# A change to a kernel

A Trainium2 kernel in raw Bass. Each change is traced through the code before it is run; then its result is given, and at the end why.

## The inputs

From the reference program:

~~~python
kernel_name = 'mk_perceiver_d2_seqx_r4_fcc7f2'
~~~

The reference program's inputs, by name, type and shape:

~~~text
x: float32 [32, 64, 256]
ctx_1024: float32 [32, 256, 256]
itok_BxS_0_511: int32 [32, 64]
fside_SxS2_0: float32 [64, 256]
L0_xattn_w_kv_comp: float32 [256, 64]
L0_xattn_w_q_down: float32 [256, 96]
L0_xattn_w_q_up: float32 [96, 1024]
L0_xattn_w_q_rope: float32 [96, 1024]
L0_xattn_w_k_up: float32 [64, 1024]
L0_xattn_w_k_rope: float32 [64, 64]
L0_xattn_w_v_up: float32 [64, 1024]
L0_xattn_w_out: float32 [1024, 256]
L0_attn_W_in: float32 [1024, 256]
L0_attn_conv_w: float32 [512, 4]
L0_attn_conv_b: float32 [512]
L0_attn_W_x: float32 [96, 512]
L0_attn_W_dt: float32 [512, 64]
L0_attn_b_dt: float32 [512]
L0_attn_A_log: float32 [512, 16]
L0_attn_Dp: float32 [512]
L0_attn_W_out: float32 [256, 512]
L0_ffn_gate_w: float32 [64, 256]
L0_ffn_gate_b: float32 [64]
L0_ffn_w1: float32 [64, 176, 256]
L0_ffn_w2: float32 [64, 256, 176]
L0_ffn_w3: float32 [64, 176, 256]
L0_ffn_ws1: float32 [352, 256]
L0_ffn_ws2: float32 [256, 352]
L0_ffn_ws3: float32 [352, 256]
L1_xattn_Wq: float32 [16, 256, 16]
L1_xattn_bq: float32 [16, 16]
L1_xattn_Wk: float32 [16, 256, 16]
L1_xattn_bk: float32 [16, 16]
L1_xattn_Wv: float32 [16, 256, 16]
L1_xattn_bv: float32 [16, 16]
L1_xattn_Wo: float32 [256, 256]
L1_xattn_bo: float32 [256]
L1_attn_Wq: float32 [256, 256]
L1_attn_Wk: float32 [256, 256]
L1_attn_Wv: float32 [256, 256]
L1_attn_Wo: float32 [256, 256]
L1_ffn_w_router: float32 [256, 64]
L1_ffn_b_router: float32 [64]
L1_ffn_we_gate: float32 [64, 256, 128]
L1_ffn_we_up: float32 [64, 256, 128]
L1_ffn_we_down: float32 [64, 128, 256]
L1_ffn_ws_gate: float32 [256, 128]
L1_ffn_ws_up: float32 [256, 128]
L1_ffn_ws_down: float32 [128, 256]
~~~

## The kernel

This version passes the check below. Parts that the changes do not touch are left out, as marked.

~~~python
from contextlib import ExitStack
import numpy as np
import concourse.bass as bass
from concourse import mybir
F32 = mybir.dt.float32
I32 = mybir.dt.int32
U32 = mybir.dt.uint32
BF16 = mybir.dt.bfloat16
F16 = mybir.dt.float16
ALU = mybir.AluOpType
ACT = mybir.ActivationFunctionType
AX_X = mybir.AxisListType.X
P = 128
B, S, D = 32, 64, 256
SK = 256
T = B * S
NT = T // P
KD = D // P
H = 16
LN_EPS = 1e-5
NEG = -1.0e30
HD, KVC, QC, RD = 64, 64, 96, 64
LOOK = 3
KROWS = B * SK
DI, NST, DTR, KC = 512, 16, 64, 4
NCH = DI // P
GT = 512
NG = T // GT
E = 64
# ... lines 30 to 37 left out
HK = 16
class Stage:
    def __init__(self, nc, name):
        self.nc, self.name, self.ctx, self.sems = nc, name, ExitStack(), {}
    def sb(self, name, shape, dt=F32):
        return self.ctx.enter_context(self.nc.sbuf_tensor(f"{self.name}_{name}", shape, dt))
    def ps(self, name, shape):
        return self.ctx.enter_context(self.nc.psum_tensor(f"{self.name}_{name}", shape, F32))
    def sem(self, name, u=0):
        if (name, u) not in self.sems:
            self.sems[name, u] = self.nc.alloc_semaphore(f"{self.name}_{name}{u}")
        return self.sems[name, u]
def bc(ap, shape):
    return ap.broadcast_to(shape)
class RowStats:
    def __init__(self, st, e):
        self.st, self.e = st, e
        self.stats = st.sb("stats", [P, NT, 6])
        self.mean = st.sb("mean", [P, NT])
        self.rstd = st.sb("rstd", [P, NT])
        self.tmp = st.sb("lntmp", [P, 2, NT])
        self.bias = st.sb("lnbias", [P, NT])
    def vector_stats(self, v):
        st, X = self.st, self.e["X"]
# ... lines 62 to 65 left out
        v.tensor_tensor(self.tmp[:, 0, :], s[:, :, 1], s[:, :, 4], ALU.add).then_inc(st.sem("ln"), 1)
        v.tensor_tensor(self.tmp[:, 1, :], s[:, :, 1], s[:, :, 4], ALU.subtract).then_inc(st.sem("ln"), 1)
        v.tensor_tensor(self.rstd[:, :], s[:, :, 2], s[:, :, 5], ALU.add).then_inc(st.sem("ln"), 1)
        v.wait_ge(st.sem("ln"), 3)
        v.tensor_scalar(self.mean[:, :], self.tmp[:, 0, :], 0.5, None, ALU.mult).then_inc(st.sem("ln"), 1)
        v.scalar_tensor_tensor(self.tmp[:, 1, :], self.tmp[:, 1, :], 0.25, self.tmp[:, 1, :],
                               ALU.mult, ALU.mult).then_inc(st.sem("ln"), 1)
        v.tensor_scalar(self.rstd[:, :], self.rstd[:, :], 1.0 / D, LN_EPS, ALU.mult, ALU.add).then_inc(st.sem("ln"), 1)
        v.wait_ge(st.sem("ln"), 6)
# ... lines 75 to 78 left out
    def scalar_std(self, a):
        st = self.st
        a.wait_ge(st.sem("ln_var"), 1)
        a.activation(self.tmp[:, 1, :], self.tmp[:, 0, :], ACT.Sqrt).then_inc(st.sem("ln_std"), 1)
    def vector_bias(self, v):
        v.scalar_tensor_tensor(self.bias[:, :], self.mean[:, :], -1.0, self.rstd[:, :], ALU.mult, ALU.mult).then_inc(self.st.sem("ln_bias"), 1)
class LayerNorm(RowStats):
    def __init__(self, st, e, other=None):
        RowStats.__init__(self, st, e)
        self.xs = st.sb("xs", [P, 2, D])
        self.psT = st.ps("psT", [P, 512])
        self.shared = other is None
        self.banks = [self.psT, self.psT if other is None else other]
    def vector_tile(self, v, p, u):
        st, X, t = self.st, self.e["X"], 2 * p + u
        v.wait_ge(st.sem("xs_free", u), p)
        v.tensor_scalar(self.xs[:, u, :], X[:, t, :], self.mean[:, bass.ds(t, 1)],
                        self.rstd[:, bass.ds(t, 1)], ALU.subtract, ALU.mult).then_inc(st.sem("xs_ready", u), 1)
    def tensor_tile(self, pe, p, u):
        st = self.st
# ... lines 99 to 106 left out
    def scalar_tile(self, a, p, u, out):
        st = self.st
        a.wait_ge(st.sem("xs_free", u), p + 1)
        carry_waits(a, st.sem("passed_act"))
        a.activation(out, self.banks[u][:, 0:D].rearrange("p (k n) -> p k n", k=KD), ACT.Copy).then_inc(st.sem("xnT_ready", u), 1)
def pipelined(eng, front, back, n=NT // 2):
# ... lines 113 to 121 left out
def in_steps(eng, parts, n, R, order=None):
    lag = len(parts) - 1
    assert n > lag // R
    def step(p, j, begun=lag + 1, over=0):
        for i in order or range(lag + 1):
            a = j + lag - i
            if parts[i] and over <= i < begun:
                parts[i](p + a // R, a % R)
    for j in range(-lag, 0):
        step(0, j, begun=lag + j + 1)
# ... lines 132 to 137 left out
def carry_waits(eng, passed):
    eng.sem_inc(passed, 1)
def stage_mla(nc, e, d):
    st = Stage(nc, "a")
    sb, ps, sem = st.sb, st.ps, st.sem
    X, ident = e["X"], e["ident"]
# ... lines 144 to 150 left out
        wk = sb("wk", [P, KD, W2])
        wq = sb("wq", [QC, H, W2])
        wo = sb("wo", [P, H // 2, D])
# ... lines 154 to 156 left out
        rows = sb("rows", [P, 2, NT])
# ... lines 158 to 163 left out
        tab = sb("tab", [P, 2, 4, W2])
        ra = sb("ra", [P, 2, 2, 4, RD])
        mrow = sb("mrow", [1, 2, 2, W2])
        ln = LayerNorm(st, e)
        xts = sb("xts", [P, 2, KD, P])
# ... lines 169 to 175 left out
        mx = sb("mx", [P, 2, 4, H])
        ol = sb("ol", [P, 2, 3, H, KVC])
        oT = sb("oT", [P, 2, 8, P])
# ... lines 179 to 185 left out
        LOADS = [(kcompT[:, :], d["kcompT"]), (krope[:, :], d["krope"]), (qup[:, :, :], d["qup"]),
                 (kup[:, :, :], d["kup"]), (vup[:, :, :], d["vup"]), (wout[:, :, :], d["wout"]),
                 (wqd[:, :, :], d["wqd"]), (wk[:, :, 0:KVC], d["kcomp"]), (wq[:, :, KVC:W2], d["qrope"]),
                 (cosk[:, :, :], d["cosk"]), (sink[:, :, :], d["sink"]), (cosq[:, :], d["cosq"]),
                 (sinq[:, :], d["sinq"]), (segi[:, :], d["seg"]), (rows[:, :, :], d["rows"]),
                 (meanw[:, :], d["meanw"])]
        W_ALL = 16 * len(LOADS)
# ... lines 193 to 199 left out
                    sp.dma_start(dst, src).then_inc(sem("weights"), 16)
# ... lines 201 to 203 left out
                        sp.dma_start(c[:, u], ctx_v[2 * p + u]).then_inc(sem("ctx", u), 16)
            @block.tensor
            def _(pe):
                pe.wait_ge(sem("weights"), W_ALL)
# ... lines 208 to 226 left out
                    pe.wait_ge(sem("ctx", u), 16 * (p + 1))
                    pe.wait_ge(sem("rope", u), p)
# ... lines 229 to 235 left out
                    pe.wait_ge(sem("rope", u), p + 1)
# ... lines 237 to 273 left out
                        g.wait_ge(sem("rope", u), p + 1)
# ... lines 275 to 282 left out
                v.wait_ge(sem("weights"), W_ALL)
# ... lines 284 to 314 left out
                        v.tensor_tensor(ra[:, u, 0], kr, cosk[:, :, :], ALU.mult).then_inc(sem("ra", u), 1)
                        v.tensor_tensor(ra[:, u, 1, :, 0:hf], kr[:, :, hf:RD], sink[:, :, 0:hf], ALU.mult).then_inc(sem("ra", u), 1)
                        v.tensor_tensor(ra[:, u, 1, :, hf:RD], kr[:, :, 0:hf], sink[:, :, hf:RD], ALU.mult).then_inc(sem("ra", u), 1)
                        v.wait_ge(sem("ra", u), 3 * p + 3)
                        v.tensor_tensor(tab[:, u, :, KVC:W2], ra[:, u, 0], ra[:, u, 1], ALU.add).then_inc(sem("rope", u), 1)
# ... lines 320 to 323 left out
            def _(sp):
                sp.wait_ge(sem("cleared"), 1)
                for n in range(NCL):
                    sp.dma_start(y_clear[n], clear[:, :]).then_inc(sem("y_clear"), 16)
                sp.wait_ge(sem("y_clear"), 16 * NCL)
# ... lines 329 to 334 left out
                    carry_waits(g, sem("passed_pool"))
# ... lines 336 to 340 left out
                    g.wait_ge(sem("probs", u), p + 1)
# ... lines 342 to 365 left out
                    mm.then_inc(sem("q_done"), 1)
# ... lines 367 to 369 left out
                    pe.wait_ge(sem("oT"), t)
# ... lines 371 to 376 left out
                    pe.wait_ge(sem("oT"), t + 1)
                    pe.wait_ge(sem("x_added"), t)
                    for n in range(8):
                        mm = pe.matmul(aux[:, 0:D], oT[:, u, n, :], wo[:, n, :], start=(n == 0), stop=(n == 7))
                    mm.then_inc(sem("y_done"), 1)
# ... lines 382 to 390 left out
                    a.wait_ge(sem("q_done"), t + 1)
                    a.wait_ge(sem("scores", u), p)
                    a.activation(q[:, u].rearrange("p h c -> p (h c)"), psk[:, :, :].rearrange("p n c -> p (n c)"), ACT.Copy).then_inc(sem("q", u), 1)
                def exps(p, u):
                    a.wait_ge(sem("shifted", u), p + 1)
                    a.activation(sc[:, u, :, 0:LOOK], sc[:, u, :, 0:LOOK], ACT.Exp).then_inc(sem("exp", u), 1)
                def turned(p, u):
                    a.wait_ge(sem("ol_free", u), p + 1)
                    a.activation(oT[:, u].rearrange("p n c -> p (n c)"), psm[:, :, :].rearrange("p n c -> p (n c)"), ACT.Copy).then_inc(sem("oT"), 1)
# ... lines 400 to 414 left out
                    v.tensor_tensor(kk, kra[:, u, 0], kra[:, u, 1], ALU.add).then_inc(sem("kr", u), 1)
                    v.wait_ge(sem("kr", u), p + 1)
# ... lines 417 to 426 left out
                                           ALU.mult, ALU.add).then_inc(sem("scores", u), 1)
                    v.wait_ge(sem("scores", u), p + 1)
                    v.tensor_reduce(mx[:, u, 0, :], s3, AX_X, ALU.max).then_inc(sem("smax", u), 1)
                    v.wait_ge(sem("smax", u), p + 1)
                    v.tensor_tensor(s3, s3, bc(mx[:, u, 0, :, None], [P, H, LOOK]), ALU.subtract).then_inc(sem("shifted", u), 1)
                    v.wait_ge(sem("exp", u), p + 1)
# ... lines 433 to 436 left out
                    v.tensor_tensor(s3, s3, bc(mx[:, u, 2, :, None], [P, H, LOOK]), ALU.mult).then_inc(sem("probs", u), 1)
                def added(p, u):
                    t = 2 * p + u
                    v.wait_ge(sem("y_done"), t + 1)
                    v.tensor_tensor(X[:, bass.ds(t, 1), :].rearrange("p o d -> p (o d)"), X[:, bass.ds(t, 1), :].rearrange("p o d -> p (o d)"),
                                    aux[:, 0:D], ALU.add).then_inc(sem("x_added"), 1)
                in_steps(v, [front, scores, None, added], NT // 2, 2)
def stage_mamba(nc, e, d):
# ... lines 445 to 447 left out
    NB, CQ = GT // S, 2
    NQ = NST // CQ
    NU = NQ * NCH
# ... lines 451 to 741 left out
                def added(g, t):
                    s = reader_takes(v, "O", g, t)
                    v.tensor_tensor(X[:, 4 * g + t, :], X[:, 4 * g + t, :], psw[:, s, 0:D], ALU.add).then_inc(sem("psw_free", s), 1)
# ... lines 745 to 756 left out
def stage_moe(nc, e, d, layer):
# ... lines 758 to 761 left out
    K = K0 if capped else K1
    NB_ = E if capped else NB1
    NHB = 2 if capped else 1
    CW = [P, P, HB0 + I0B] if capped else [F1, F1]
# ... lines 766 to 769 left out
    R = 8
    with st.ctx:
# ... lines 772 to 868 left out
                    def rows(p, u):
                        a.wait_ge(rs("logits", u), p)
                        ln.scalar_tile(a, p, u, xnT[:, :, bass.ds(P * (2 * p + u), P)])
                        a.activation(xts[:, u], ln.banks[u][:, 0:D].rearrange("p (k n) -> p k n", k=KD), ACT.Copy).then_inc(rs("xts", u), 1)
# ... lines 873 to 887 left out
                    def step(ins):
                        n_step[0] += 1
                        ins.then_inc(rs("chain"), 1)
                        v.wait_ge(rs("chain"), n_step[0])
# ... lines 892 to 1006 left out
        with x.ctx:
# ... lines 1008 to 1016 left out
            NR, LAG = NB_ // R, 6
# ... lines 1018 to 1045 left out
                    def outputs(b):
                        j, n = b % R, b // R
                        g.wait_ge(xs("yb", b % 2), b // 2 + 1)
                        g.indirect_dma_start(out=y, out_offset=bass.IndirectOffsetOnAxis(ap=dest[:, b:b + 1], axis=0), in_=yb[:, j, :],
                                             in_offset=None, bounds_check=T * K - 1, oob_is_err=False).then_inc(xs("y_stored", j), 16)
# ... lines 1051 to 1094 left out
                    def rows(p, j):
                        u = j % 2
                        a.wait_ge(xs("xb_used", j), p + 1)
                        a.wait_ge(xs("h_done", u), used(p, j))
                        a.activation(xe[:, u].rearrange("p k n -> p (k n)"), psx[u][:, 0:D], ACT.Copy).then_inc(xs("xe", u), 1)
# ... lines 1100 to 1118 left out
                    def step(ins):
                        n_step[0] += 1
                        ins.then_inc(xs("chain"), 1)
                        v.wait_ge(xs("chain"), n_step[0])
# ... lines 1123 to 1141 left out
        with c.ctx:
# ... lines 1143 to 1149 left out
            with nc.Block() as block:
# ... lines 1151 to 1203 left out
                def _(v):
                    n_step = [0]
                    def step(ins):
                        n_step[0] += 1
                        ins.then_inc(cs("chain"), 1)
                        v.wait_ge(cs("chain"), n_step[0])
# ... lines 1210 to 1231 left out
                    for t in range(NT):
                        g, i = t // 4, t % 4
                        u, q = t % RB, t // RB
                        xt = X[:, t, :]
# ... lines 1236 to 1251 left out
def stage_cross(nc, e, d):
    st = Stage(nc, "x")
    sb, ps, sem = st.sb, st.ps, st.sem
    X, ident = e["X"], e["ident"]
    F2, HP, NR = 2, H // 2, 4
    ISC = float(HK) ** -0.5
    CB, VB = 3, 3
    with st.ctx:
        wq, wk, wv, wo = (sb(n, [P, KD, D]) for n in ("wq", "wk", "wv", "wo"))
        bq, bk, bv = (sb(n, [P, F2]) for n in ("bq", "bk", "bv"))
        bo, one = sb("bo", [1, D]), sb("one", [1, P])
        maskr, bm = sb("maskr", [P, SK]), sb("bm", [P, 2])
        xnT, qT = sb("xnT", [P, KD, T]), sb("qT", [P, F2, T])
        c = sb("c", [P, CB, KD, SK])
        kT = sb("kT", [P, 2, F2, SK])
        val = sb("val", [P, VB, 2, D])
        qblk = sb("qblk", [P, 2, F2, 2, S])
        s = sb("s", [P, 2, HP, SK])
        mx, nm, sm, rs_ = (sb(n, [P, 2, HP]) for n in ("mx", "nm", "sm", "rs"))
        pT = sb("pT", [P, 2, HP, 2, P])
        ov, oT = sb("ov", [P, F2, S]), sb("oT", [P, 2, F2, P])
        bias = sb("bias", [1, D])
        LOADS = [(wq[:, :, :], d["x_wq"]), (wk[:, :, :], d["x_wk"]), (wv[:, :, :], d["x_wv"]), (wo[:, :, :], d["x_wo"]),
                 (bq[:, :], d["x_bq"]), (bk[:, :], d["x_bk"]), (bv[:, :], d["x_bv"]), (bo[:, :], d["x_bo"]),
                 (one[:, :], d["ones"][0:1, :]), (maskr[0:S, :], d["x_mask"]), (maskr[S:P, :], d["x_mask"]), (bm[:, :], d["pair_mask"])]
        W_ALL = 16 * len(LOADS)
        q = Stage(nc, "xq")
        qs = q.sem
# ... lines 1280 to 1285 left out
                def _(sp):
                    for dst, src in LOADS:
                        sp.dma_start(dst, src).then_inc(qs("weights"), 16)
                    sp.wait_ge(qs("weights"), W_ALL)
# ... lines 1290 to 1322 left out
                def _(v):
                    ln.vector_stats(v)
                    with v.Fori(0, NT // 2) as p:
                        for u in range(2):
                            ln.vector_tile(v, p, u)
        psS = ps("psS", [P, NR, F2, SK])
        psP = [ps(f"psP{n}", [P, 512]) for n in range(2)]
        psK = ps("psK", [P, 2, D])
        psO = ps("psO", [P, 512])
        po = psO[:, 0:D].rearrange("p (f h n) -> p f h n", f=F2, h=2)
        with nc.Block() as block:
# ... lines 1334 to 1341 left out
            def _(g):
                def queries(b):
# ... lines 1344 to 1349 left out
                def probs(b, h):
                    g.wait_ge(sem("rsum"), 2 * b + h + 1)
                    half = s[:, b % 2, 4 * h:4 * h + 4, :]
                    g.tensor_tensor(half, half, bc(rs_[:, b % 2, 4 * h:4 * h + 4, None], [P, 4, SK]), ALU.mult).then_inc(sem("probs"), 1)
# ... lines 1354 to 1364 left out
            def _(pe):
                def keys(b):
# ... lines 1367 to 1373 left out
                def values(b):
# ... lines 1375 to 1379 left out
                def scores(b):
# ... lines 1381 to 1389 left out
                def turn(b, i):
# ... lines 1391 to 1394 left out
                    for j in range(4):
                        hp, t = 2 * i + j // 2, j % 2
                        mm = pe.transpose(psP[n][:, j * P:(j + 1) * P], s[:, b % 2, hp, t * P:(t + 1) * P], ident[:, :])
                    mm.then_inc(sem("p_turned", n), 1)
                def outputs(b):
# ... lines 1400 to 1406 left out
                    for f in range(F2):
                        for t in range(2):
                            for r in range(NR):
                                lo = f * P + 32 * r
# ... lines 1411 to 1413 left out
                def project(p):
# ... lines 1415 to 1439 left out
            def _(a):
                def keys(b):
# ... lines 1442 to 1447 left out
                def values(b):
                    a.wait_ge(sem("v_done"), b + 1)
                    if b >= VB:
                        a.wait_ge(sem("o_done"), b - VB + 1)
                    a.activation(val[:, b % VB], psK[:, :, :], ACT.Copy).then_inc(sem("v_out"), 1)
                def exps(b, h, part):
# ... lines 1454 to 1462 left out
                def turned(b, i):
                    a.wait_ge(sem("p_turned", 1), 2 * b + i // 2 + 1)
                    if b >= 2:
                        a.wait_ge(sem("o_done"), b - 1)
                    a.activation(pT[:, b % 2, 2 * i:2 * i + 2].rearrange("p h t n -> p (h t n)"), psP[1][:, :], ACT.Copy).then_inc(sem("pT", 1), 1)
# ... lines 1468 to 1488 left out
            def _(v):
                def scores(b, h):
                    v.wait_ge(sem("s_done"), b + 1)
                    for hp in range(4 * h, 4 * h + 4):
                        r, f = hp // 2, hp % 2
                        ins = v.tensor_tensor_reduce(s[:, b % 2, hp, :], psS[:, r, f, :], maskr[:, :], 1.0, -3.0e38, ALU.add, ALU.max,
                                                     mx[:, b % 2, hp:hp + 1])
                    ins.then_inc(sem("masked"), 1)
                    v.wait_ge(sem("masked"), 2 * b + h + 1)
                    half = slice(4 * h, 4 * h + 4)
                    v.tensor_scalar(nm[:, b % 2, half], mx[:, b % 2, half], -ISC, None, ALU.mult).then_inc(sem("nm"), 1)
                def sums(b, h):
                    v.wait_ge(sem("exp"), 2 * b + h + 1)
                    half = slice(4 * h, 4 * h + 4)
                    v.reciprocal(rs_[:, b % 2, half], sm[:, b % 2, half]).then_inc(sem("rsum"), 1)
                def turned(b, i):
                    v.wait_ge(sem("p_turned", 0), 2 * b + i // 2 + 1)
                    if b >= 2:
                        v.wait_ge(sem("o_done"), b - 1)
                    v.tensor_copy(pT[:, b % 2, 2 * i:2 * i + 2].rearrange("p h t n -> p (h t n)"), psP[0][:, :]).then_inc(sem("pT", 0), 1)
                def take(b):
                    p, u = b // 2, b % 2
                    v.wait_ge(sem("o_done"), b + 1)
                    if p >= 2:
                        v.wait_ge(sem("y_done"), p - 1)
                    if b:
                        v.wait_ge(sem("taken"), b)
                    v.tensor_scalar(ov[:, :, :], po[:, :, 0, :], bm[:, 0:1], None, ALU.mult).then_inc(sem("first"), 1)
                    v.wait_ge(sem("first"), b + 1)
                    v.scalar_tensor_tensor(oT[:, p % 2, :, S * u:S * u + S], po[:, :, 1, :], bm[:, 1:2], ov[:, :, :], ALU.mult, ALU.add
                                           ).then_inc(sem("taken"), 1)
                def finish(p):
                    v.wait_ge(sem("y_done"), p + 1)
                    v.tensor_tensor(X[:, p, :], X[:, p, :], psO[:, D:2 * D], ALU.add).then_inc(sem("x_added"), 1)
                for b in range(2):
                    for h in range(2):
                        scores(b, h)
                for h in range(2):
                    sums(0, h)
                for b in range(B):
                    turned(b, 0)
                    if b:
                        take(b - 1)
                    turned(b, 2)
                    if b + 1 < B:
                        sums(b + 1, 0)
                    if b + 2 < B:
                        scores(b + 2, 0)
                    if b % 2 == 0 and b:
                        finish(b // 2 - 1)
                    if b + 1 < B:
                        sums(b + 1, 1)
                    if b + 2 < B:
                        scores(b + 2, 1)
                take(B - 1)
                finish(NT - 1)
def stage_self(nc, e, d):
    st = Stage(nc, "s")
    sb, ps, sem = st.sb, st.ps, st.sem
# ... lines 1548 to 1805 stand in the diff
        X = ctx.enter_context(nc.sbuf_tensor("X", [P, NT, D], F32))
        ident = ctx.enter_context(nc.sbuf_tensor("ident", [P, P], F32))
        loaded = ctx.enter_context(nc.semaphore("x_loaded"))
        e = {"X": X, "ident": ident}
        d["out"] = out
        with nc.Block() as block:
            @block.sync
            def _(sp):
                sp.dma_start(X[:, :, :], d["x"].rearrange("(t p) d -> p t d", p=P)).then_inc(loaded, 16)
                sp.dma_start(ident[:, :], d["ident"]).then_inc(loaded, 16)
                sp.wait_ge(loaded, 32)
        for s in stages:
            with nc.cleanup_on_exit():
                s(nc, e, d)
def rope_tables(pos, dim, base=10000.0):
    half = dim // 2
    inv = (np.float32(1.0) / np.power(np.float32(base), np.arange(half, dtype=np.float32) / np.float32(half))).astype(np.float32)
    ang = pos.astype(np.float32)[:, None] * inv
    c, s = np.cos(ang).astype(np.float32), np.sin(ang).astype(np.float32)
    return np.concatenate([c, c], 1), np.concatenate([-s, s], 1)
def layout(i):
    f = {}
    c = np.ascontiguousarray
    f["x"] = c(i["x"].reshape(T, D))
    f["ident"] = np.eye(P, dtype=np.float32)
    ctx = i["ctx_1024"]
    f["ctxT"] = c(ctx.reshape(B, SK, KD, P).transpose(0, 3, 2, 1))
    f["seg"] = c(i["itok_BxS_0_511"].reshape(NT, P).T)
    w = i["L0_xattn_w_kv_comp"]
    f["kcompT"] = c(w.T)
    f["kcomp"] = c(w.reshape(KD, P, KVC).transpose(1, 0, 2))
# ... lines 1837 to 1846 left out
    cq, sq = rope_tables(np.arange(P) % S, RD)
    f["cosq"], f["sinq"] = cq, -sq
    b = np.arange(T).reshape(NT, P).T // S
    f["rows"] = c(np.stack([b * SK, KROWS + b], 1).astype(np.float32))
# ... lines 1851 to 1900 left out
    f["s_cos"], f["s_sin"] = c(np.tile(cs.T, (P // HK, 1))), c(np.tile(sn.T, (P // HK, 1)))
# ... lines 1902 to 1920 left out
~~~

## The check

Each version is built for the chip and then run in the instruction-level simulator with its race detector on. The run must end, and the outputs must be finite and agree with the reference within bounds. A version can fail by a data race, a semaphore race, a deadlock, NaN or inf, wrong values, a read of memory that it has not written, or a refusal by the build. The simulator fills memory that was never written with NaN and refuses most reads of bytes that still belong to an earlier tile.

## Change 1, to the kernel above

~~~diff
--- before.py
+++ after.py
@@ -1548,258 +1548,295 @@
     X, ident = e["X"], e["ident"]
     F2, HP, NR = 2, H // 2, 4
     ISC = float(HK) ** -0.5
+    SB, VB = 3, 4
     with st.ctx:
         wq, wqs, wk, wks, wv, wo = (sb(n, [P, KD, D]) for n in ("wq", "wqs", "wk", "wks", "wv", "wo"))
-        cos, sin = sb("cos", [P, S]), sb("sin", [P, S])
+        turns = sb("turns", [P, 2, S])
         causal, bm, hm = sb("causal", [P, S]), sb("bm", [P, 2]), sb("hm", [P, 2])
-        xnT = sb("xnT", [P, KD, T])
-        qT, kT = sb("qT", [P, F2, T]), sb("kT", [P, F2, T])
-        vall = sb("vall", [P, NT, D])
-        q = Stage(nc, "sq")
-        qs = q.sem
-        with q.ctx:
-            ln = LayerNorm(q, e, q.ps("psT2", [P, 512]))
-            xts = q.sb("xts", [P, 2, KD, P])
-            ra = q.sb("ra", [P, 2, 2, GT])
-            psv = q.ps("psv", [P, 512])
-            pr = [[q.ps(f"pr{n}{m}", [P, GT]) for m in range(2)] for n in range(2)]
-            LOADS = [(wq[:, :, :], d["s_wq"]), (wqs[:, :, :], d["s_wqs"]), (wk[:, :, :], d["s_wk"]), (wks[:, :, :], d["s_wks"]),
-                     (wv[:, :, :], d["s_wv"]), (wo[:, :, :], d["s_wo"]), (cos[:, :], d["s_cos"]), (sin[:, :], d["s_sin"]),
-                     (causal[:, :], d["s_causal"]), (bm[:, :], d["pair_mask"]), (hm[:, :], d["half_mask"])]
-            W_ALL = 16 * len(LOADS)
-            UNITS = [(w, ws, out, f) for w, ws, out in ((wq, wqs, qT), (wk, wks, kT)) for f in range(F2)]
-            with nc.Block() as block:
-                @block.sync
-                def _(sp):
-                    for dst, src in LOADS:
-                        sp.dma_start(dst, src).then_inc(qs("weights"), 16)
-                    sp.wait_ge(qs("weights"), W_ALL)
-                @block.tensor
-                def _(pe):
-                    def values(p, u):
-                        pe.wait_ge(qs("weights"), W_ALL)
-                        pe.wait_ge(qs("xts", u), p + 1)
-                        pe.wait_ge(qs("v_out", 1 - u), p + u)
-                        for k in range(KD):
-                            mm = pe.matmul(psv[:, 0:D], xts[:, u, k, :], wv[:, k, :], start=(k == 0), stop=(k == KD - 1))
-                        mm.then_inc(qs("v_done", u), 1)
-                    in_steps(pe, [lambda p, u: ln.tensor_tile(pe, p, u), values], NT // 2, 2)
-                    with pe.Fori(0, NG) as g:
-                        for i, (w, ws, _, f) in enumerate(UNITS):
-                            n = i % 2
-                            pe.wait_ge(qs("turned", n), 4 * g + 2 * (i // 2))
-                            for m, ww in enumerate((w, ws)):
-                                for k in range(KD):
-                                    mm = pe.matmul(pr[n][m][:, :], ww[:, k, f * P:(f + 1) * P], xnT[:, k, bass.ds(GT * g, GT)], start=(k == 0), stop=(k == KD - 1))
-                            mm.then_inc(qs("qk", n), 1)
-                @block.scalar
-                def _(a):
-                    ln.scalar_std(a)
-                    def rows(p, u):
-                        a.wait_ge(qs("v_done", u), p)
-                        ln.scalar_tile(a, p, u, xnT[:, :, bass.ds(P * (2 * p + u), P)])
-                        a.activation(xts[:, u], ln.banks[u][:, 0:D].rearrange("p (k n) -> p k n", k=KD), ACT.Copy).then_inc(qs("xts", u), 1)
-                    def values(p, u):
-                        a.wait_ge(qs("v_done", u), p + 1)
-                        carry_waits(a, qs("passed_act"))
-                        a.activation(vall[:, bass.ds(2 * p + u, 1), :].rearrange("p o d -> p (o d)"), psv[:, 0:D], ACT.Copy).then_inc(qs("v_out", u), 1)
-                    in_steps(a, [rows, values], NT // 2, 2)
-                @block.vector
-                def _(v):
-                    ln.vector_stats(v)
-                    with v.Fori(0, NT // 2) as p:
-                        for u in range(2):
-                            ln.vector_tile(v, p, u)
-                    v.wait_ge(qs("weights"), W_ALL)
-                    with v.Fori(0, NG) as g:
-                        for i, (_, _, out, f) in enumerate(UNITS):
-                            n = i % 2
-                            v.wait_ge(qs("qk", n), 2 * g + i // 2 + 1)
-                            shape = [P, GT // S, S]
-                            for m, tab in enumerate((cos, sin)):
-                                v.tensor_tensor(ra[:, n, m, :].rearrange("p (b s) -> p b s", s=S), pr[n][m][:, :].rearrange("p (b s) -> p b s", s=S),
-                                                bc(tab[:, None, :], shape), ALU.mult).then_inc(qs("turned", n), 1)
-                            v.wait_ge(qs("turned", n), 4 * g + 2 * (i // 2) + 2)
-                            carry_waits(v, qs("passed_dve"))
-                            v.tensor_tensor(out[:, f, bass.ds(GT * g, GT)], ra[:, n, 0, :], ra[:, n, 1, :], ALU.add).then_inc(qs("rotated", n), 1)
-        kb = sb("kb", [P, 2, F2, P])
-        vb = sb("vb", [P, 2, 2, D])
+        ln = RowStats(st, e)
+        xs = sb("xs", [P, 2, D])
+        xnT = sb("xnT", [P, 2, KD, P])
+        ra = sb("ra", [P, 2, 2, F2 * P])
+        qr = sb("qr", [P, F2 * P])
         qblk = sb("qblk", [P, 2, F2, 2, 2, S])
-        s = sb("s", [P, 2, NR, F2, 2, S])
-        mx = sb("mx", [P, 2, 4, 4 * NR])
+        kr = sb("kr", [P, 2, F2, P])
+        val = sb("val", [P, VB, 2, D])
+        s = sb("s", [P, SB, NR, F2, 2, S])
+        mx = sb("mx", [P, SB, 3, 4 * NR])
         pT = sb("pT", [P, 2, HP, P])
-        oc, oT = sb("oc", [P, D]), sb("oT", [P, F2, P])
+        ov, oT = sb("ov", [P, 2, F2, S]), sb("oT", [P, 2, F2, P])
         psS = ps("psS", [P, NR, 512])
         psP = ps("psP", [P, 2, 512])
-        psO = ps("psO", [P, HP, 2, 32])
-        NP2 = NT // 2
-        def schedule(eng, start, step, finish):
-            start()
-            step(0, 0, False, True)
-            step(0, 1, True, True)
-            with eng.Fori(1, NP2 - 1) as p:
-                step(p, 0, True, True)
-                step(p, 1, True, True)
-            step(NP2 - 1, 0, True, False)
-            step(NP2 - 1, 1, True, False)
-            finish(NP2 - 1, 1)
-        def before(p, u):
-            return (p, 0) if u == 1 else (p - 1, 1)
+        psO = ps("psO", [P, 2, F2, 2, S])
+        psQ = ps("psQ", [P, 512])
+        LOADS = [(wq[:, :, :], d["s_wq"]), (wqs[:, :, :], d["s_wqs"]), (wk[:, :, :], d["s_wk"]), (wks[:, :, :], d["s_wks"]),
+                 (wv[:, :, :], d["s_wv"]), (wo[:, :, :], d["s_wo"]), (turns[:, 0, :], d["s_cos"]), (turns[:, 1, :], d["s_sin"]),
+                 (causal[:, :], d["s_causal"]), (bm[:, :], d["pair_mask"]), (hm[:, :], d["half_mask"])]
+        W_ALL = 16 * len(LOADS)
+        def heads(t):
+            return s[:, t % SB].rearrange("p r f b k -> p (r f b) k")
+        def stat(t, n):
+            return mx[:, t % SB, n, :, None]
         with nc.Block() as block:
+            @block.sync
+            def _(sp):
+                for dst, src in LOADS:
+                    sp.dma_start(dst, src).then_inc(sem("weights"), 16)
+                sp.wait_ge(sem("weights"), W_ALL)
             @block.gpsimd
             def _(g):
-                def queries(p, u):
-                    t = 2 * p + u
-                    g.wait_ge(sem("s_done", u), p)
-                    carry_waits(g, sem("passed_pool"))
-                    for f in range(F2):
-                        for b in range(2):
-                            g.tensor_tensor(qblk[:, u, f, b], bc(qT[:, f, bass.ds(P * t + S * b, S)].rearrange("p (o n) -> p o n", o=1), [P, 2, S]),
-                                            bc(bm[:, :, None], [P, 2, S]), ALU.mult)
-                    g.tensor_copy(kb[:, u], kT[:, :, bass.ds(P * t, P)]).then_inc(sem("ready", u), 1)
-                def start():
-                    queries(0, 0)
-                    queries(0, 1)
-                def step(p, u, joined, ahead):
-                    g.wait_ge(sem("o_done", u), p)
-                    carry_waits(g, sem("passed_pool"))
-                    g.tensor_tensor(vb[:, u], bc(vall[:, bass.ds(2 * p + u, 1), :], [P, 2, D]), bc(hm[:, :, None], [P, 2, D]),
-                                    ALU.mult).then_inc(sem("v_ready", u), 1)
-                    if ahead:
-                        queries(p + 1, u)
-                def finish(p, u):
-                    pass
-                schedule(g, start, step, finish)
+                g.wait_ge(sem("weights"), W_ALL)
+                def queries(t):
+                    g.wait_ge(sem("rq"), t + 1)
+                    if t:
+                        g.wait_ge(sem("qblk"), t)
+                    g.tensor_tensor(qr[:, :], ra[:, 0, 0, :], ra[:, 0, 1, :], ALU.add).then_inc(sem("qr"), 1)
+                    g.wait_ge(sem("qr"), t + 1)
+                    if t >= 2:
+                        g.wait_ge(sem("s_done"), t - 1)
+                    g.tensor_tensor(qblk[:, t % 2].rearrange("p f b h n -> p (f b) h n"), bc(qr[:, :].rearrange("p (o n) -> p o n", n=S)[:, :, None, :], [P, 4, 2, S]),
+                                    bc(bm[:, None, :, None], [P, 4, 2, S]), ALU.mult).then_inc(sem("qblk"), 1)
+                def keys(t):
+                    g.wait_ge(sem("rk"), t + 1)
+                    if t >= 2:
+                        g.wait_ge(sem("s_done"), t - 1)
+                    g.tensor_tensor(kr[:, t % 2].rearrange("p f n -> p (f n)"), ra[:, 1, 0, :], ra[:, 1, 1, :], ALU.add).then_inc(sem("kr"), 1)
+                def shifted(t):
+                    g.wait_ge(sem("max"), t + 1)
+                    g.tensor_tensor(heads(t), heads(t), bc(stat(t, 0), [P, 4 * NR, S]), ALU.subtract).then_inc(sem("shifted"), 1)
+                def probs(t):
+                    g.wait_ge(sem("rsum"), t + 1)
+                    g.tensor_tensor(heads(t), heads(t), bc(stat(t, 2), [P, 4 * NR, S]), ALU.mult).then_inc(sem("probs"), 1)
+                for t in range(2):
+                    queries(t)
+                    keys(t)
+                    shifted(t)
+                probs(0)
+                queries(2)
+                keys(2)
+                for t in range(NT):
+                    if t + 1 < NT:
+                        probs(t + 1)
+                    if t + 3 < NT:
+                        queries(t + 3)
+                    if t + 2 < NT:
+                        shifted(t + 2)
+                    if t + 3 < NT:
+                        keys(t + 3)
             @block.tensor
             def _(pe):
-                def scores(p, u):
-                    pe.wait_ge(sem("ready", u), p + 1)
-                    pe.wait_ge(sem("masked", 1 - u), p + u)
+                pe.wait_ge(sem("weights"), W_ALL)
+                def rows(t):
+                    pe.wait_ge(sem("xs"), t + 1)
+                    for k in range(KD):
+                        mm = pe.transpose(psQ[:, D + k * P:D + (k + 1) * P], xs[:, t % 2, k * P:(k + 1) * P], ident[:, :])
+                    mm.then_inc(sem("t_done"), 1)
+                def queries(t):
+                    pe.wait_ge(sem("xnT"), t + 1)
+                    if 1 <= t <= 3:
+                        pe.wait_ge(sem("val"), t)
+                    if t > 3:
+                        pe.wait_ge(sem("x_added"), t - 3)
+                    for m, w in enumerate((wq, wqs)):
+                        for f in range(F2):
+                            for k in range(KD):
+                                mm = pe.matmul(psQ[:, (2 * m + f) * P:(2 * m + f + 1) * P], w[:, k, f * P:(f + 1) * P], xnT[:, t % 2, k, :],
+                                               start=(k == 0), stop=(k == KD - 1))
+                    mm.then_inc(sem("q_done"), 1)
+                def keys(t):
+                    pe.wait_ge(sem("rq"), t + 1)
+                    for m, w in enumerate((wk, wks)):
+                        for f in range(F2):
+                            for k in range(KD):
+                                mm = pe.matmul(psQ[:, (2 * m + f) * P:(2 * m + f + 1) * P], w[:, k, f * P:(f + 1) * P], xnT[:, t % 2, k, :],
+                                               start=(k == 0), stop=(k == KD - 1))
+                    mm.then_inc(sem("k_done"), 1)
+                def values(t):
+                    pe.wait_ge(sem("rk"), t + 1)
+                    for k in range(KD):
+                        mm = pe.matmul(psQ[:, 0:D], xnT[:, t % 2, k, :], wv[:, k, :], start=(k == 0), stop=(k == KD - 1))
+                    mm.then_inc(sem("v_done"), 1)
+                    if t + 1 < NT:
+                        rows(t + 1)
+                def scores(t):
+                    pe.wait_ge(sem("qblk"), t + 1)
+                    pe.wait_ge(sem("kr"), t + 1)
+                    if t:
+                        pe.wait_ge(sem("masked"), t)
                     for f in range(F2):
                         for b in range(2):
                             for r in range(NR):
                                 o = (2 * f + b) * S
-                                mm = pe.matmul(psS[:, r, o:o + S], qblk[32 * r:32 * r + 32, u, f, b].rearrange("p a n -> p (a n)"),
-                                               kb[32 * r:32 * r + 32, u, f, S * b:S * b + S], start=True, stop=True)
-                    mm.then_inc(sem("s_done", u), 1)
-                def turn_oc(p, u, last=False):
-                    pe.wait_ge(sem("oc"), 2 * p + u + 1)
-                    if not last:
-                        pe.wait_ge(sem("pT", 0), 2 * p + u + 2)
-                    for f in range(F2):
-                        mm = pe.transpose(psP[:, 0, f * P:(f + 1) * P], oc[:, f * P:(f + 1) * P], ident[:, :])
-                    mm.then_inc(sem("oc_turned"), 1)
-                def project(p, u, last=False):
-                    pe.wait_ge(sem("oT"), 2 * p + u + 1)
-                    if not last:
-                        pe.wait_ge(sem("pT", 1), 2 * p + u + 2)
-                    for f in range(F2):
-                        mm = pe.matmul(psP[:, 1, 0:D], oT[:, f, :], wo[:, f, :], start=(f == 0), stop=(f == F2 - 1))
-                    mm.then_inc(sem("y_done"), 1)
-                def start():
-                    scores(0, 0)
-                    scores(0, 1)
-                def step(p, u, joined, ahead):
-                    t = 2 * p + u
-                    pe.wait_ge(sem("exp", u), p + 1)
-                    if joined:
-                        pe.wait_ge(sem("oT"), t - 1)
-                        pe.wait_ge(sem("x_added"), t - 1)
-                    for h in range(2):
+                                mm = pe.matmul(psS[:, r, o:o + S], qblk[32 * r:32 * r + 32, t % 2, f, b].rearrange("p a n -> p (a n)"),
+                                               kr[32 * r:32 * r + 32, t % 2, f, S * b:S * b + S], start=True, stop=True)
+                    mm.then_inc(sem("s_done"), 1)
+                def turn(t, h):
+                    pe.wait_ge(sem("probs"), t + 1)
+                    if t:
                         pe.wait_ge(sem("pT", h), t)
-                        for i in range(4):
-                            hp = 4 * h + i
-                            mm = pe.transpose(psP[:, h, i * P:(i + 1) * P], s[:, u, hp // 2, hp % 2].rearrange("p b k -> p (b k)"), ident[:, :])
-                        mm.then_inc(sem("p_turned", h), 1)
-                    if joined:
-                        turn_oc(*before(p, u))
-                    if ahead:
-                        scores(p + 1, u)
-                    if joined:
-                        project(*before(p, u))
+                    for i in range(4):
+                        hp = 4 * h + i
+                        mm = pe.transpose(psP[:, h, i * P:(i + 1) * P], s[:, t % SB, hp // 2, hp % 2].rearrange("p b k -> p (b k)"), ident[:, :])
+                    mm.then_inc(sem("p_turned", h), 1)
+                def outputs(t):
                     for h in range(2):
                         pe.wait_ge(sem("pT", h), t + 1)
-                    pe.wait_ge(sem("v_ready", u), p + 1)
-                    pe.wait_ge(sem("oc"), t)
-                    for hp in range(HP):
-                        r, f = hp // 2, hp % 2
-                        mm = pe.matmul(psO[:, hp], pT[:, u, hp, :],
-                                       vb[:, u, :, f * P + 32 * r:f * P + 32 * r + 32], start=True, stop=True)
-                    mm.then_inc(sem("o_done", u), 1)
-                def finish(p, u):
-                    turn_oc(p, u, True)
-                    project(p, u, True)
-                schedule(pe, start, step, finish)
+                    pe.wait_ge(sem("val"), t + 1)
+                    if t:
+                        pe.wait_ge(sem("taken"), t)
+                    for b in range(2):
+                        for f in range(F2):
+                            for r in range(NR):
+                                lo = f * P + 32 * r
+                                mm = pe.matmul(psO[32 * r:32 * r + 32, b, f].rearrange("p h n -> p (h n)"), val[:, t % VB, b, lo:lo + 32], pT[:, t % 2, 2 * r + f, :],
+                                               start=True, stop=True)
+                    mm.then_inc(sem("o_done"), 1)
+                def project(t):
+                    pe.wait_ge(sem("taken"), t + 1)
+                    if t + 3 < NT:
+                        pe.wait_ge(sem("val"), t + 4)
+                        pe.wait_ge(sem("xnT"), min(t + 5, NT))
+                    else:
+                        pe.wait_ge(sem("x_added"), t)
+                    for f in range(F2):
+                        mm = pe.matmul(psQ[:, 0:D], oT[:, t % 2, f, :], wo[:, f, :], start=(f == 0), stop=(f == F2 - 1))
+                    mm.then_inc(sem("y_done"), 1)
+                rows(0)
+                for t in range(3):
+                    queries(t)
+                    keys(t)
+                    values(t)
+                    if t < 2:
+                        scores(t)
+                for t in range(NT):
+                    turn(t, 0)
+                    if t:
+                        project(t - 1)
+                    turn(t, 1)
+                    if t + 3 < NT:
+                        queries(t + 3)
+                    if t + 2 < NT:
+                        scores(t + 2)
+                    if t + 3 < NT:
+                        keys(t + 3)
+                    outputs(t)
+                    if t + 3 < NT:
+                        values(t + 3)
+                project(NT - 1)
             @block.scalar
             def _(a):
-                def exps(p, u):
-                    a.wait_ge(sem("shifted", u), p + 1)
-                    a.activation(s[:, u], s[:, u], ACT.Exp, scale=ISC).then_inc(sem("exp", u), 1)
-                def start():
-                    exps(0, 0)
-                def step(p, u, joined, ahead):
-                    a.wait_ge(sem("p_turned", 0), 2 * p + u + 1)
-                    a.activation(pT[:, u, 0:4].rearrange("p h n -> p (h n)"), psP[:, 0, :], ACT.Copy).then_inc(sem("pT", 0), 1)
-                    if joined:
-                        finish(*before(p, u))
-                    if u == 0:
-                        exps(p, 1)
-                    elif ahead:
-                        exps(p + 1, 0)
-                def finish(p, u):
-                    t = 2 * p + u
-                    a.wait_ge(sem("y_done"), t)
-                    a.wait_ge(sem("oc_turned"), t + 1)
-                    a.activation(oT[:, :, :].rearrange("p f n -> p (f n)"), psP[:, 0, 0:D], ACT.Copy).then_inc(sem("oT"), 1)
-                schedule(a, start, step, finish)
+                ln.scalar_std(a)
+                a.wait_ge(sem("ln_bias"), 1)
+                a.wait_ge(sem("weights"), W_ALL)
+                def normed(t):
+                    if t >= 2:
+                        a.wait_ge(sem("t_done"), t - 1)
+                    a.activation(xs[:, t % 2, :], X[:, t, :], ACT.Identity, bias=ln.bias[:, t:t + 1], scale=ln.rstd[:, t:t + 1]).then_inc(sem("xs"), 1)
+                def rows(t):
+                    a.wait_ge(sem("t_done"), t + 1)
+                    if t >= 2:
+                        a.wait_ge(sem("v_done"), t - 1)
+                    a.activation(xnT[:, t % 2].rearrange("p k n -> p (k n)"), psQ[:, D:2 * D], ACT.Copy).then_inc(sem("xnT"), 1)
+                def values(t):
+                    a.wait_ge(sem("v_done"), t + 1)
+                    if t >= VB:
+                        a.wait_ge(sem("o_done"), t - VB + 1)
+                    for b in range(2):
+                        ins = a.activation(val[:, t % VB, b, :], psQ[:, 0:D], ACT.Copy, scale=hm[:, b:b + 1])
+                    ins.then_inc(sem("val"), 1)
+                def exps(t):
+                    a.wait_ge(sem("shifted"), t + 1)
+                    a.activation(heads(t), heads(t), ACT.Exp, scale=ISC).then_inc(sem("exp"), 1)
+                def turned(t, h):
+                    a.wait_ge(sem("p_turned", h), t + 1)
+                    if t >= 2:
+                        a.wait_ge(sem("o_done"), t - 1)
+                    a.activation(pT[:, t % 2, 4 * h:4 * h + 4].rearrange("p h n -> p (h n)"), psP[:, h, :], ACT.Copy).then_inc(sem("pT", h), 1)
+                normed(0)
+                normed(1)
+                rows(0)
+                normed(2)
+                for t in range(3):
+                    values(t)
+                    rows(t + 1)
+                    normed(t + 3)
+                    if t < 2:
+                        exps(t)
+                for t in range(NT):
+                    turned(t, 0)
+                    turned(t, 1)
+                    if t + 2 < NT:
+                        exps(t + 2)
+                    if t + 3 < NT:
+                        values(t + 3)
+                    if t + 4 < NT:
+                        rows(t + 4)
+                    if t + 6 < NT:
+                        normed(t + 6)
             @block.vector
             def _(v):
-                def shifted(p, u, ahead):
-                    v.wait_ge(sem("s_done", u), p + 1)
-                    if ahead:
-                        v.wait_ge(sem("p_turned", 1), 2 * p + u - 1)
-                    carry_waits(v, sem("passed_dve"))
-                    sv = s[:, u].rearrange("p r f b k -> p r (f b) k")
-                    flat = s[:, u].rearrange("p r f b k -> p (r f b) k")
-                    v.tensor_tensor(sv, psS[:, :, 0:4 * S].rearrange("p r (o k) -> p r o k", k=S), bc(causal[:, None, None, :], [P, NR, 4, S]),
-                                    ALU.add).then_inc(sem("masked", u), 1)
-                    v.wait_ge(sem("masked", u), p + 1)
-                    v.tensor_reduce(mx[:, u, 0, :], flat, AX_X, ALU.max).then_inc(sem("max", u), 1)
-                    v.wait_ge(sem("max", u), p + 1)
-                    v.tensor_tensor(flat, flat, bc(mx[:, u, 0, :, None], [P, 4 * NR, S]), ALU.subtract).then_inc(sem("shifted", u), 1)
-                def start():
-                    shifted(0, 0, False)
-                    shifted(0, 1, False)
-                def step(p, u, joined, ahead):
-                    t = 2 * p + u
-                    v.wait_ge(sem("exp", u), p + 1)
-                    v.tensor_reduce(mx[:, u, 1, :], s[:, u].rearrange("p r f b k -> p (r f b) k"), AX_X, ALU.add).then_inc(sem("sum", u), 1)
-                    v.wait_ge(sem("p_turned", 1), t + 1)
-                    v.tensor_copy(pT[:, u, 4:8].rearrange("p h n -> p (h n)"), psP[:, 1, :]).then_inc(sem("pT", 1), 1)
-                    v.wait_ge(sem("sum", u), p + 1)
-                    v.reciprocal(mx[:, u, 2, :], mx[:, u, 1, :]).then_inc(sem("rsum", u), 1)
-                    v.wait_ge(sem("rsum", u), p + 1)
-                    if joined:
-                        finish(*before(p, u))
-                    if ahead:
-                        shifted(p + 1, u, True)
-                    v.wait_ge(sem("oc_turned"), t)
-                    v.wait_ge(sem("o_done", u), p + 1)
+                ln.vector_stats(v)
+                ln.vector_bias(v)
+                v.wait_ge(sem("weights"), W_ALL)
+                def rope(t, n, done, out):
+                    v.wait_ge(sem(done), t + 1)
+                    if t:
+                        v.wait_ge(sem(out), t)
+                    shape = [P, 2, 2 * F2, S]
+                    v.tensor_tensor(ra[:, n].rearrange("p m (o x) -> p m o x", x=S), psQ[:, :].rearrange("p (m o x) -> p m o x", m=2, x=S),
+                                    bc(turns[:, :, None, :], shape), ALU.mult).then_inc(sem("rq" if n == 0 else "rk"), 1)
+                def queries(t):
+                    rope(t, 0, "q_done", "qr")
+                def keys(t):
+                    rope(t, 1, "k_done", "kr")
+                def masked(t):
+                    v.wait_ge(sem("s_done"), t + 1)
+                    if t >= SB:
+                        v.wait_ge(sem("p_turned", 1), t - SB + 1)
+                    v.tensor_tensor(s[:, t % SB].rearrange("p r f b k -> p r (f b) k"), psS[:, :, 0:4 * S].rearrange("p r (o k) -> p r o k", k=S),
+                                    bc(causal[:, None, None, :], [P, NR, 4, S]), ALU.add).then_inc(sem("masked"), 1)
+                    v.wait_ge(sem("masked"), t + 1)
+                    v.tensor_reduce(mx[:, t % SB, 0, :], heads(t), AX_X, ALU.max).then_inc(sem("max"), 1)
+                def sums(t):
+                    v.wait_ge(sem("exp"), t + 1)
+                    v.tensor_reduce(mx[:, t % SB, 1, :], heads(t), AX_X, ALU.add).then_inc(sem("sum"), 1)
+                    v.wait_ge(sem("sum"), t + 1)
+                    v.reciprocal(mx[:, t % SB, 2, :], mx[:, t % SB, 1, :]).then_inc(sem("rsum"), 1)
+                def take(t):
+                    v.wait_ge(sem("o_done"), t + 1)
+                    if t >= 2:
+                        v.wait_ge(sem("y_done"), t - 1)
+                    if t:
+                        v.wait_ge(sem("taken"), t)
+                    v.tensor_scalar(ov[:, :, :, :], psO[:, :, :, 0, :], bm[:, 0:1], None, ALU.mult).then_inc(sem("first"), 1)
+                    v.wait_ge(sem("first"), t + 1)
                     for b in range(2):
-                        for h2 in range(2):
-                            lo = S * h2
-                            src = psO[lo:lo + S, :, b, HK * h2:HK * h2 + HK].rearrange("p (r f) c -> p r f c", f=F2)
-                            w = bc(mx[lo:lo + S, u, 2, :].rearrange("p (r f b) -> p r f b", f=F2, b=2)[:, :, :, b:b + 1], [S, NR, F2, HK])
-                            out = oc[S * b:S * b + S, :].rearrange("p (f r c) -> p r f c", f=F2, r=NR)[:, :, :, HK * h2:HK * h2 + HK]
-                            ins = v.tensor_tensor(out, src, w, ALU.mult)
-                    ins.then_inc(sem("oc"), 1)
-                def finish(p, u):
-                    t = 2 * p + u
+                        ins = v.scalar_tensor_tensor(oT[:, t % 2, :, S * b:S * b + S], psO[:, b, :, 1, :], bm[:, 1:2], ov[:, b, :, :],
+                                                     ALU.mult, ALU.add)
+                    ins.then_inc(sem("taken"), 1)
+                def added(t):
                     v.wait_ge(sem("y_done"), t + 1)
-                    carry_waits(v, sem("passed_dve"))
-                    xt = X[:, bass.ds(t, 1), :].rearrange("p o d -> p (o d)")
-                    v.tensor_tensor(xt, xt, psP[:, 1, 0:D], ALU.add).then_inc(sem("x_added"), 1)
-                schedule(v, start, step, finish)
+                    v.tensor_tensor(X[:, t, :], X[:, t, :], psQ[:, 0:D], ALU.add).then_inc(sem("x_added"), 1)
+                for t in range(2):
+                    queries(t)
+                    keys(t)
+                    masked(t)
+                sums(0)
+                queries(2)
+                keys(2)
+                for t in range(NT):
+                    if t + 1 < NT:
+                        sums(t + 1)
+                    if t:
+                        added(t - 1)
+                    if t + 3 < NT:
+                        queries(t + 3)
+                    if t + 2 < NT:
+                        masked(t + 2)
+                    if t + 3 < NT:
+                        keys(t + 3)
+                    take(t)
+                added(NT - 1)
 def build(nc, d, out, stages):
     ctx = ExitStack()
     with ctx:
~~~

### Trace

1. Diff hunks, all in `stage_self`.
   - `SB, VB = 3, 4` are new slot counts.
   - `cos`/`sin` merge into `turns`. Whole-T `qT`, `kT`, `vall` and the inner stage `q` go. Per-tile `xs`, `xnT`, `ra`, `qr`, `kr`, `val` arrive.
   - `LayerNorm` becomes `RowStats`, so `psT` goes.
   - PSUM is `psS` (4 banks), `psP` (2), `psO` and `psQ` (512 fp32, one bank, shared by all projections).
   - The `schedule`/`Fori` code goes, so every engine is unrolled over NT = 16. Semaphores lose their parity index.
   - GpSimd now does the rope sum, block queries, shift and normalisation. TensorE does rows, queries, keys, values, scores, turn, outputs and project. ScalarE does normalisation and copies. VectorE does rope, mask, sums, take and residual.

2. Space. `psO` holds 2·2·2·64 = 512 fp32, one bank; 4+2+1+1 = 8 banks, exactly the PSUM. In SBUF the largest new tile is `s`, 3·4·2·2·64·4 = 12 KiB per partition, while whole-T tensors leave. No pressure.

3. Do the operands fit their engines? GpSimd touches `ra`, `qr`, `qblk`, `kr`, `s`, `mx` and `bm`, all SBUF. Each VectorE op has at most one PSUM input: `psQ` with `turns`, `psS` with `causal`, `psO` with `ov`. `ACT.Copy, scale=hm[:, b:b + 1]` is a [128,1] pointer scale, which the ScalarE page of the Trainium skill allows for an ACTIVATE; a builder rule special to Copy is not shown.

4. Values and layout. `psQ` column block 2m+f carries projection m, half f. `ra[:, n]` is (m, f, b, s), and `turns[:, m]` is cos then sin. `qr` split by S gives o = 2f+b, matching `(f b)` in `qblk`. `scores` writes bank r at (2f+b)·S. `turn` takes hp//2 = r and hp%2 = f, and `outputs` reads `pT[..., 2 * r + f, :]` with channels `f*P + 32*r`. `hm` selects the keys of batch b; `bm` selects the head of the pair in `take`. Consistent. In `scores` each row tile r has its own bank, and column tiles in `outputs` write separate quadrants of `psO`.

5. Could a slot be overwritten early?
   - `masked(t)` with t ≥ 3 waits `p_turned[1]` ≥ t-2, which is after `turn(t-3, 1)`; TensorE matmuls complete in order, so half 0 is done too.
   - `val` slot t%4 waits `o_done` ≥ t-3, meaning `outputs(t-4)` done.
   - `xnT` slot waits `v_done` ≥ t-1, the last reader of tile t-2.
   - `xs` waits `t_done` ≥ t-1. `pT` waits `o_done` ≥ t-1. `oT` waits `y_done` ≥ t-1.
   - `ra` slots wait `qr`/`kr` ≥ t. `qr` waits `qblk` ≥ t.
   These all hold.

6. Deadlock? First trips: ACT `normed(0)`, `normed(1)`; PE `rows(0)` at xs=1; ACT `rows(0)` gives xnT=1; PE `queries(0)` to rq=1, `keys(0)` to rk=1, `values(0)`, `rows(1)`, `scores(0)`; DVE `masked(0)`; Pool `shifted(0)`; ACT `exps(0)`. DVE `sums(0)` then lets `queries(2)` go.
   Middle, PE trip t=1: `project(0)` waits taken 1, val 4, xnT 5. ACT trip 0 gives `values(3)` and `rows(4)`, from v_done 4 and t_done 5 issued at PE trip 0. `queries(4)` waits x_added 1, given by DVE `added(0)` in trip 1.
   Last: `project(12)` waits val 16 and xnT min(17,16)=16; `project(13)` waits x_added 13. All can be met. Every semaphore except the DMA's is raised by one engine in order.

7. Now the single bank `psQ`, use by use.
   - `queries(t)` waits xnT ≥ t+1, hence both ACT reads of the bank before it (`values(t-1)` precedes `rows(t)` on ACT). For t > 3 it also waits x_added ≥ t-3, which closes the VectorE read of `project(t-4)`.
   - `keys(t)` waits rq ≥ t+1, after the rope read. `values(t)` waits rk ≥ t+1.
   - `project(t)` waits val and xnT, though xnT covers columns D:2D, which it does not write: it keeps bank accesses apart.
   - `rows(t+1)` follows `values(t)`: its only wait is `pe.wait_ge(sem("xs"), t + 1)` with its own index.

8. Does that xs wait order `rows(t+1)` after ACT's read of values(t)? Run t=0. PE finishes the matmul into `psQ[:, 0:D]` and `mm.then_inc(sem("v_done"), 1)` makes v_done=1. PE then needs xs ≥ 2, which `normed(1)` gave before ACT `rows(0)`, hence before `values(0)`. So the transposes into `psQ[:, D + k * P:...]` go at once.
   Meanwhile ACT `values(0)` waits only v_done ≥ 1 and runs two activations reading `psQ[:, 0:D]`. No semaphore stands between these reads and those writes; val is not waited for by `rows`, and ACT does not wait t_done before `values`.

9. Middle trip: PE `values(7)`, `rows(8)` needs xs ≥ 9, from `normed(8)`, issued in ACT trip t=2. ACT `values(7)` comes in trip t=4. Unordered again. It recurs for every t up to 14, since `if t + 1 < NT` excludes only 15.

10. Is it a conflict, since columns 0:D and D:2D are disjoint? The PSUM page of the Trainium skill says two engines on one bank and quadrant at once raise a collision whichever bytes they touch, a TensorE write against a ScalarE read included, and that software must guard by bank. Both accesses span all 128 partitions of one 2 KiB bank. The column split therefore does not close it.

11. Remaining places. `psO`: `outputs` waits taken ≥ t, after all the VectorE reads of the tile before. `psP[:, h]`: `turn` waits `pT[h]` ≥ t. `psS`: `scores` waits masked ≥ t. `rows` of ACT against PE: next PE writer is `queries(t)` or `project`, both behind xnT. X: `added(t)` comes long after `normed(t)` through the tile's chain. The `rstd` write before `vector_bias` lies in omitted lines 75 to 78 and cannot be judged.

12. Weighing. Layout, slots and waits otherwise close. The open place is `rows(t + 1)` writing bank `psQ` while ScalarE's `values(t)` reads it, met first at t=0 with the transposes ready, and nothing orders them. A detector working at bank level should report this before any output compares. The remaining doubt is whether it would compare only bytes, in which case a pass looks likely. Forecast: a data race through a PSUM bank conflict.

Verdict before the run: it fails with a data race (chance of passing: 30 in 100).

### Result

The version failed with a data race.

~~~text
PsumBankConflict: PSUM bank conflict (core 0): Activation READ(s_psQ) and the earlier PE WRITE(s_psQ) both use PSUM bank 7, partitions 0-31, and nothing orders them: the earlier instruction is PE instruction #3699 and engine Activation is only synchronized with PE instructions through #3697.
Prior Instruction I-12219 :  PE Matmult out=[dt.float32@s_psQ_set+384:[[512, 128], [1, 128]]] in=[dt.float32@ident_set:[[128, 128], [1, 128]], dt.float32@s_xs_set+384:[[512, 128], [1, 128]]] start_tensor_calc=True stop_tensor_calc=True is_transpose=True tile_size=(128, 128) tile_position=(0, 0)  update:S[s_t_done0]++1
Current Instruction I-13494 : ACT Activation wait:S[s_v_done0]>=1 out=[dt.float32@s_val_set:[[2048, 128], [1, 256]]] in=[dt.float32@s_psQ_set:[[512, 128], [1, 256]], 0, dt.float32@s_hm_set:[[2, 128], [1, 1]], 0] func=ActivationFunctionType.Copy 
~~~

## Trying a fix

Steps 8 to 10 found this fault. PE instruction #3699 is the last transpose of `rows(1)` into `s_psQ`; the Activation reading `s_psQ` into `s_val` waits only `s_v_done0` ≥ 1. A repair must hold `rows(t + 1)` until `val` reaches t + 1.

~~~diff
--- before.py
+++ after.py
@@ -1658,4 +1658,5 @@
                     mm.then_inc(sem("v_done"), 1)
                     if t + 1 < NT:
+                        pe.wait_ge(sem("val"), t + 1)
                         rows(t + 1)
                 def scores(t):
~~~

`val` is raised by the second of the two ScalarE reads, so the transposes start after both. The new risk is a deadlock: ScalarE's `values(t + 3)` stands behind `exps(t + 2)`, but that needs only `scores(t + 2)`, issued earlier on PE; in the prologue `exps(t - 1)` likewise needs only `scores(t - 1)`. The other writers of `psQ` are guarded by `rq`, `rk`, `xnT`, `val` or `x_added`. Left-out lines and values not yet compared remain as doubt. Chance of passing: 88 in 100.

The patched version passed the check.

The run confirms that the wait on `val` closes the bank conflict and that no further fault shows in the check; the patched version was not run on a chip. It cures the fault, giving up the overlap of `rows(t + 1)` with ScalarE's `values(t)`. The forecast's "needs only `scores(t + 2)`" is false: GpSimd's `shifted(t + 2)` also stands behind `queries(t + 3)`, but its TensorE work too is issued earlier. The try's "A repair must hold" is too strict: a ScalarE wait in `values(t)` on the `t_done` of `rows(t + 1)` would order the same two accesses the other way round.

## Why change 1 failed

The deciding rule is the PSUM page of the Trainium skill: two engines must not access one bank and quadrant at once, even in disjoint columns. The page measures error 1004 and wrong reads, so a chip is exposed too (not run).

Before the change the products stood apart: values went to `psv`, guarded by `v_done` and `v_out`, and the transposes to the banks of `LayerNorm`. Packing both into `psQ` made the next tile's transposes depend on a copy from which they take no data.

The trace in hindsight. Step 8 decided it, and step 10 closed the disjoint-column escape with the bank rule. The message settles the doubt in step 12 whether only bytes are compared: columns 0 to 255 were read and 384 to 511 written, yet it objected.

Step 9's claim for every t up to 14 holds in the code, since `if t + 1 < NT` skips 15, but the message shows only the first case. Step 3's doubt about `ACT.Copy` with `scale=hm[:, b:b + 1]` is settled as far as the check goes by the patched version, which keeps it and passes. Step 11 left `rstd` open on omitted lines; the pass shows no fault there.

To carry over. When several products are packed into one PSUM bank, check that waits order every two accesses by different engines to one quadrant of that bank, reads against reads included, even where the columns are disjoint and each access's own data wait is already met.
